# A change to a kernel

A Trainium2 kernel in raw Bass. Each change is traced through the code before it is run; then its result is given, and at the end why.

## The inputs

From the reference program:

~~~python
kernel_name = 'mk_gnn_preln_d2_gnn_r8_378f46'
~~~

The reference program's inputs, by name, type and shape:

~~~text
x: float32 [6250, 128]
src: int32 [200000]
dst: int32 [200000]
edge_attr_128: float32 [200000, 128]
L0_gnn_msg_W1: float32 [384, 128]
L0_gnn_msg_b1: float32 [128]
L0_gnn_msg_W2: float32 [128, 128]
L0_gnn_msg_b2: float32 [128]
L0_gnn_upd_W1: float32 [256, 128]
L0_gnn_upd_b1: float32 [128]
L0_gnn_upd_W2: float32 [128, 128]
L0_gnn_upd_b2: float32 [128]
L0_gnn_ln_gamma: float32 [128]
L0_gnn_ln_beta: float32 [128]
L1_gnn_W_l: float32 [128, 128]
L1_gnn_b_l: float32 [128]
L1_gnn_W_r: float32 [128, 128]
L1_gnn_b_r: float32 [128]
L1_gnn_att: float32 [4, 32]
L1_gnn_bias: float32 [128]
~~~

## The kernel

This version passes the check below. Parts that the changes do not touch are left out, as marked.

~~~python
from contextlib import ExitStack
import concourse.bass as bass
from concourse import mybir
F32 = mybir.dt.float32
BF16 = mybir.dt.bfloat16
I32 = mybir.dt.int32
I16 = mybir.dt.int16
ALU = mybir.AluOpType
ACT = mybir.ActivationFunctionType
P = 128
J = 4
EG = P * J
W = 32
H = 4
U = 8
NTB = 7
HALF = NTB * P // 2
BIG = 1.0e30
# ... lines 19 to 23 left out
SLOPE = 0.2
# ... lines 25 to 29 left out
def hold(eng, sem, count):
    if isinstance(count, int) and count <= 0:
        return
    eng.wait_ge(sem, count)
    if not isinstance(count, int):
        eng.sem_inc(GATES[str(eng.engine)], 1)
# ... lines 36 to 41 left out
        rnd = rnd - 1
# ... lines 43 to 47 left out
    for rnd in range(min(peel, full)):
# ... lines 49 to 55 left out
        last = full if rest else full - 1
# ... lines 57 to 68 left out
def gnn_program(nc, t):
    N = t["x"].shape[0]
    E = t["src"].shape[0]
# ... lines 72 to 76 left out
    NR = -(-E // (EG * U))
    G = NR * U
    NBLK = -(-G // P)
    while G % NBLK:
        NBLK += 1
    GB = G // NBLK
    LAST = N - (N // P) * P
# ... lines 84 to 86 left out
    k.NR, k.G, k.NBLK, k.GB, k.LAST = NR, G, NBLK, GB, LAST
    k.groups = -(-E // EG)
    k.tiles = -(-N // P)
# ... lines 90 to 93 left out
    with ExitStack() as ctx:
# ... lines 95 to 103 left out
        k.tab_l = dram("tab_l", [NP, P], F32)
        k.tab_r = dram("tab_r", [NP, P], F32)
        k.tab_r3 = dram("tab_r3", [NP, 3, P], BF16)
        k.tab_es = dram("tab_es", [H, NP], F32)
        k.dst_rows = dram("dst_rows", [G, EG], I16)
        k.X = sb("X", [P, NT, P], F32)
        k.HT = sb("HT", [P, NP + LEAD * P], F32)
        k.acc = sb("acc", [P, 2, NP], F32)
# ... lines 112 to 120 left out
        k.ident = sb("ident", [P, P], F32)
        k.ones = sb("ones", [P, P], F32)
# ... lines 123 to 135 left out
        k.eps = sb("eps", [P, 1], F32)
# ... lines 137 to 139 left out
        k.u1 = sb("u1", [P, 2, P], F32)
        k.u2 = sb("u2", [P, P], F32)
        k.wl = sb("wl", [P, P], F32)
        k.wr = sb("wr", [P, P], F32)
        k.wlr = sb("wlr", [P, 2, P], F32)
        k.w2u = sb("w2u", [P, P], F32)
        k.b2u = sb("b2u", [P, 1], F32)
        k.wsum = sb("wsum", [P, P], F32)
        k.ub2_bc = sb("ub2_bc", [P, P], F32)
# ... lines 149 to 151 left out
        k.gamma_bc = sb("gamma_bc", [P, P], F32)
        k.beta_bc = sb("beta_bc", [P, P], F32)
        k.blr_bc = sb("blr_bc", [P, 2, P], F32)
        k.ub1 = sb("ub1", [P, 1], F32)
        k.bl = sb("bl", [P, 1], F32)
        k.br = sb("br", [P, 1], F32)
        k.blr = sb("blr", [P, 1], F32)
        k.bias = sb("bias", [P, 1], F32)
# ... lines 160 to 162 left out
        k.att_wn = sb("att_wn", [P, P], F32)
        k.bank = [ctx.enter_context(nc.psum_tensor(f"bank{i}", [P, 512], F32)) for i in range(8)]
# ... lines 165 to 192 left out
def prelude(nc, t, k, ctx, sems, ring, xn, at, r1, spare, stats):
    E, G, GB, NBLK, NT = k.E, k.G, k.GB, k.NBLK, k.NT
# ... lines 195 to 226 left out
    def tiles(c):
        return slice(c * CH, c * CH + size(c))
    def wide(c):
        return slice(0, size(c) * P)
    def loaded(c):
        return next(n for n in range(len(cuts) - 1) if cuts[n + 1] > c * CH)
    n_x = [16 * ((min(b, nt) > a) + (bool(k.LAST) and a <= nt < b)) for a, b in zip(cuts, cuts[1:])]
    n_rows = 16 * (sum(1 for b in range(NBLK) if full > b * GB) + bool(rest))
# ... lines 235 to 338 left out
    def first_scalar(act):
# ... lines 340 to 342 left out
        for n in range(NC + 3):
# ... lines 344 to 351 left out
            if 0 <= n - 1 < NC:
# ... lines 353 to 355 left out
                for q in range(min(size(c), CH - 1)):
                    i = c * CH + q
                    last = act.activation(xn[c % 2][:, q, :], k.X[:, i, :], ACT.Identity, scale=rs[:, i:i + 1],
                                          bias=nm[:, i:i + 1])
# ... lines 360 to 375 left out
    def first_gpsimd(pool):
# ... lines 377 to 399 left out
        def scale(c):
# ... lines 401 to 491 left out
    def first_vector(dve, idx_ready):
        links = [0]
        def link(ins):
            links[0] += 1
            ins.then_inc(s["s_chain"], 1)
            dve.wait_ge(s["s_chain"], links[0])
# ... lines 498 to 506 left out
        for n in range(steps):
# ... lines 508 to 539 left out
            if 0 <= n - 1 < NC:
# ... lines 541 to 543 left out
                dve.scalar_tensor_tensor(out=nm[:, tiles(c)], in0=mv[:, tiles(c), 0], scalar=-1.0, in1=rs[:, tiles(c)],
                                         op0=ALU.mult, op1=ALU.mult).then_inc(s["a_nm"], 1)
# ... lines 546 to 596 left out
        for c in range(2):
            dve.wait_ge(s["a_bp"], c + 1)
            dve.tensor_tensor(bt[c][:, 0:early(c), :],
                              p_ab[c][:, 0:early(c) * P].rearrange("p (t d) -> p t d", d=P),
                              k.b1_bc[:].unsqueeze(1).to_broadcast([P, early(c), P]), ALU.add).then_inc(s["a_b"], 1)
        for c in range(2):
            dve.wait_ge(s["a_hi"], c + 1)
            dve.tensor_tensor(r1[c][:, 0:early(c), :], bt[c][:, 0:early(c), :], b3[c][:, 0:early(c), 0, :],
                              ALU.subtract).then_inc(s["a_r"], 1)
        for c in range(2):
            dve.wait_ge(s["a_mid"], c + 1)
            dve.tensor_tensor(b3[c][:, 0:early(c), 2, :], r1[c][:, 0:early(c), :], b3[c][:, 0:early(c), 1, :],
                              ALU.subtract).then_inc(s["a_lo"], 1)
# ... lines 610 to 633 left out
def stage_indices(dve, k, r, g, half):
    dve.tensor_copy(r.idx[half][:], k.src_t[:, bass.ds(g, U // 2), :]).then_inc(r.s_idx, 1)
def gather_rounds(pool, k, r, table, s_freed):
    def body(rnd, slots, _):
        for u in slots:
            g = rnd * U + u
            half, i = u // (U // 2), u % (U // 2)
# ... lines 641 to 652 left out
        self.groups = -(-k.E // EG)
# ... lines 654 to 661 left out
class Chain:
    def __init__(self, eng, sem, size, step):
        self.eng, self.sem, self.size, self.step, self.n = eng, sem, size, step, 0
    def link(self, ins):
        self.n += 1
        assert self.n <= self.size
        ins.then_inc(self.sem, 1)
        hold(self.eng, self.sem, self.step * self.size + self.n)
    def done(self):
# ... lines 671 to 683 left out
def general_hot(dve, k, hot, g, w):
    return dve.scalar_tensor_tensor(
        out=hot[:], in0=k.iota_w[:].unsqueeze(1).to_broadcast([P, J, W]), scalar=k.gen_base[:, bass.ds(w, 1)],
        in1=k.dst_t[:, bass.ds(g, 1), :].rearrange("p a j -> p (a j)").unsqueeze(2).to_broadcast([P, J, W]),
        op0=ALU.add, op1=ALU.is_equal)
def edges_mlp(nc, t, k):
    G, NR = k.G, k.NR
    ea = t["edge_attr_128"]
    full, rest = k.E // EG, k.E % EG
    with ExitStack() as ctx:
        sems = Sems(nc, ctx)
        r = edge_slots(ctx, nc, sems, "m", 2 * U)
# ... lines 696 to 702 stand in the diff
        attr_t = [sb(f"m_attr_t{q}", [P, EG], F32) for q in range(2)]
        hot_t = [sb(f"m_hot_t{q}", [P, EG], BF16) for q in range(2)]
        hot = [sb(f"m_hot{q}", [P, J, W], F32) for q in range(4)]
        pre = [sb(f"m_pre{q}", [P, EG], F32) for q in range(2)]
        hid = [sb(f"m_hid{q}", [P, J, P + 1], F32) for q in range(2)]
        part = [sb(f"m_part{q}", [P, P + 1], F32) for q in range(2)]
        p_attr, p_hid, p_sums = k.bank[0:2], k.bank[2:4], k.bank[4:6]
        p_part = [b[:, 0:P + 1] for b in p_sums]
        p_agg = [b[:, 2 * P:2 * P + 2 * W] for b in p_sums]
        p_t, p_y = k.bank[6], k.bank[7]
        tiles = sb("n_tiles", [P, 10, P], F32)
        hot_wide = hot[0][:].unsqueeze(1).rearrange("p a j w -> p a (j w)")
        tile_v, tile_u, tile_y, tile_t1, tile_hx, tile_zb, tile_zt, tile_r1 = (tiles[:, n] for n in range(8))
        tile_h, tile_hb, tile_ht, tile_b, tile_br, tile_t2 = tile_v, tile_v, tile_u, tile_y, tile_t1, tile_hx
        tile_rows = tiles[:, 8:10]
        tile_b3 = sb("n_b3", [P, 3, P], BF16)
        first_sync, store_early, first_scalar, first_gpsimd, first_tensor, first_vector = prelude(
            nc, t, k, ctx, sems, r.ring, [b[:].rearrange("p (t d) -> p t d", d=P) for b in attr_t],
            [b[:].rearrange("p (t d) -> p t d", d=P) for b in pre],
            [hid[1][:, :, 0:P], hot_wide],
            tiles[:].rearrange("p n d -> p (n d)"),
            hid[0][:].rearrange("p j d -> p (j d)")[:, 0:6 * k.NT])
        tile_r3 = sb("n_r3", [P, 3, P], BF16)
# ... lines 726 to 733 stand in the diff
            return bass.ds(b * P, P)
        def x_tile(b):
            return k.X[:, bass.ds(b, 1), :].rearrange("p a d -> p (a d)")
        def summed(b):
            return min((b + 1) * U + LATE, k.groups) if isinstance(b, int) else (b + 1) * U + LATE
        def lead(rnd):
            return None if isinstance(rnd, int) and rnd >= k.groups // U else rnd
        def pe_tile(pe, rnd, u):
            b, c, d = tile(rnd, 2), tile(rnd, 3), lead(rnd)
            if u == 4 and d is not None:
                hold(pe, s["n_hb"], d + 1)
                hold(pe, s["n_bb"], d)
                if b is not None:
                    hold(pe, s["n_ys"], b + 1)
                pe.matmul(p_y[:, 0:P], lhsT=tile_hb, rhs=k.w1[:, 1, :], start=True, stop=True).then_inc(s["n_bp"], 1)
            if u == 7 and d is not None:
                hold(pe, s["n_bb"], d + 1)
            if u == 0 and b is not None:
                hold(pe, s["m_agg"], summed(b))
                hold(pe, s["n_zb"], b)
                pe.matmul(p_t[:, 0:P], lhsT=k.u1[:, 0, :], rhs=k.HT[:, cols(b)], start=True, stop=False)
                pe.matmul(p_t[:, 0:P], lhsT=k.w2u[:], rhs=k.acc[:, 0, cols(b)], start=False, stop=True
                          ).then_inc(s["n_u"], 1)
            if u == 2 and b is not None:
                hold(pe, s["n_hx"], b + 1)
                hold(pe, s["n_ut"], b + 1)
                pe.matmul(p_y[:, 0:P], lhsT=tile_u, rhs=k.u2[:], start=True, stop=False)
                pe.matmul(p_y[:, 0:P], lhsT=tile_hx, rhs=k.ident[:], is_transpose=True, start=False,
# ... lines 762 to 768 stand in the diff
                hold(pe, s["n_mc"], b)
                pe.transpose(p_t[:, 0:P], tile_h, k.ident[:]).then_inc(s["n_hp"], 1)
            if u == 7 and b is not None:
                hold(pe, s["n_ht"], b + 1)
                pe.matmul(p_t[:, 0:P], lhsT=k.wlr[:, 0, :], rhs=tile_ht, start=True, stop=True)
                pe.matmul(p_t[:, P:2 * P], lhsT=k.wsum[:], rhs=tile_ht, start=True, stop=True)
                pe.matmul(p_y[:, 0:2 * P], lhsT=tile_ht, rhs=k.wlr[:].rearrange("p a d -> p (a d)"), start=True,
                          stop=True).then_inc(s["n_d"], 1)
        def act_tile(act, rnd, u):
            b, c, d = tile(rnd, 2), tile(rnd, 3), lead(rnd)
            if u == 3 and d is not None:
                if b is not None:
                    act.wait_ge(s["n_ut"], b + 1)
                after(act, s["n_bp"], d)
                act.activation(tile_hb, k.HT[:, bass.ds((d + LEAD) * P, P)], ACT.Copy).then_inc(s["n_hb"], 1)
            if u == 6 and d is not None:
                act.wait_ge(s["n_bb"], d + 1)
                after(act, s["n_bst"], 16 * d)
                act.activation(tile_b3[:, 0, :], tile_b, ACT.Copy).then_inc(s["n_bhi"], 1)
            if u == 7 and d is not None:
                act.wait_ge(s["n_br"], d + 1)
                act.activation(tile_b3[:, 1, :], tile_br, ACT.Copy).then_inc(s["n_bmid"], 1)
            if u == 1 and b is not None:
                act.activation(tile_hx, k.HT[:, cols(b)], ACT.Copy).then_inc(s["n_hx"], 1)
            if u == 1 and c is not None:
                act.wait_ge(s["n_d"], c + 1)
                act.activation(k.acc[:, 0, cols(c)], p_t[:, 0:P], ACT.Identity, bias=k.bl[:, 0:1])
                act.activation(tile_zb, p_t[:, P:2 * P], ACT.Identity, bias=k.blr[:, 0:1]).then_inc(s["n_zb"], 1)
                act.wait_ge(s["n_rows"], c + 1)
                after(act, s["n_rout"], 16 * c)
                act.activation(tile_r3[:, 0, :], tile_rows[:, 1, :], ACT.Copy).then_inc(s["n_hi"], 1)
            if u == 3 and c is not None:
                act.wait_ge(s["n_r1"], c + 1)
                act.activation(tile_r3[:, 1, :], tile_r1, ACT.Copy).then_inc(s["n_mid"], 1)
            if u == 4 and b is not None:
                act.wait_ge(s["n_var"], b + 1)
                act.activation(sd[:], mv[:, 1:2], ACT.Sqrt, bias=k.eps[:, 0:1]).then_inc(s["n_sd"], 1)
            if u == 5 and b is not None:
                act.wait_ge(s["n_var2"], b + 1)
                act.activation(sd2[:], mv2[:, 1:2], ACT.Sqrt, bias=k.eps[:, 0:1]).then_inc(s["n_sd2"], 1)
            if u == 5 and c is not None:
                act.wait_ge(s["n_m"], c + 1)
                act.activation(k.HT[:, cols(c)], p_t[:, 0:P], ACT.Copy).then_inc(s["n_mc"], 1)
            if u == 6 and b is not None:
                act.wait_ge(s["n_nm2"], b + 1)
                act.activation(tile_h, x_tile(b), ACT.Relu, scale=rs2[:, 0:1], bias=nm2[:, 0:1]
                               ).then_inc(s["n_h2"], 1)
            if u == 7 and b is not None:
                act.wait_ge(s["n_hp"], b + 1)
                act.activation(tile_ht, p_t[:, 0:P], ACT.Copy).then_inc(s["n_ht"], 1)
        def dve_tile(dve, rnd, u):
            b, c, d = tile(rnd, 2), tile(rnd, 3), lead(rnd)
            if u == 6 and d is not None:
                hold(dve, s["n_bhi"], d + 1)
                dve.tensor_tensor(tile_br, tile_b, tile_b3[:, 0, :], ALU.subtract).then_inc(s["n_br"], 1)
            if u == 7 and d is not None:
                hold(dve, s["n_bmid"], d + 1)
                dve.tensor_tensor(tile_b3[:, 2, :], tile_br, tile_b3[:, 1, :], ALU.subtract).then_inc(s["n_blo"], 1)
            if u == 2 and d is not None:
                dve.tensor_scalar(k.acc[:, :, bass.ds((d + 1) * P, P)], k.ones[:].unsqueeze(1).to_broadcast([P, 2, P]),
                                  0.0, None, ALU.mult).then_inc(s["n_clr"], 1)
            if u == 0 and c is not None:
                hold(dve, s["n_d"], c + 1)
                hold(dve, s["n_lout"], 16 * c)
                dve.tensor_tensor(tile_rows[:], p_y[:, 0:2 * P].rearrange("p (a d) -> p a d", a=2), k.blr_bc[:], ALU.add
                                  ).then_inc(s["n_rows"], 1)
            if u == 1 and b is not None:
                hold(dve, s["n_u"], b + 1)
                dve.scalar_tensor_tensor(out=tile_v, in0=k.acc[:, 1, cols(b)], scalar=k.b2u[:, 0:1], in1=p_t[:, 0:P],
                                         op0=ALU.mult, op1=ALU.add).then_inc(s["n_v"], 1)
                hold(dve, s["n_v"], b + 1)
                dve.tensor_scalar(tile_u, tile_v, k.ub1[:, 0:1], 0.0, ALU.add, ALU.max).then_inc(s["n_ut"], 1)
                dve.tensor_copy(k.acc[:, 1, cols(b)], k.ones[:])
            if u == 1 and c is not None:
                hold(dve, s["n_zb"], c + 1)
                dve.scalar_tensor_tensor(out=tile_zt, in0=tile_zb, scalar=SLOPE, in1=tile_zb, op0=ALU.mult,
                                         op1=ALU.max).then_inc(s["n_zt"], 1)
            if u == 2 and c is not None:
                hold(dve, s["n_hi"], c + 1)
                dve.tensor_tensor(tile_r1, tile_rows[:, 1, :], tile_r3[:, 0, :], ALU.subtract).then_inc(s["n_r1"], 1)
            if u == 3 and b is not None:
                hold(dve, s["n_y"], b + 1)
                dve.tensor_tensor(tile_y, p_y[:, 0:P], k.ub2_bc[:], ALU.add).then_inc(s["n_ys"], 1)
                hold(dve, s["n_ys"], b + 1)
                dve.bn_stats(st[:], tile_y).then_inc(s["n_st"], 1)
                hold(dve, s["n_st"], b + 1)
                dve.bn_aggr(mv[:], st[:]).then_inc(s["n_var"], 1)
                hold(dve, s["n_var"], b + 1)
                dve.scalar_tensor_tensor(out=tile_t1, in0=tile_y, scalar=mv[:, 0:1], in1=k.gamma_bc[:],
                                         op0=ALU.subtract, op1=ALU.mult).then_inc(s["n_t1"], 1)
            if u == 4 and b is not None:
                hold(dve, s["n_sd"], b + 1)
                dve.reciprocal(rs[:], sd[:]).then_inc(s["n_rs"], 1)
                hold(dve, s["n_rs"], b + 1)
                dve.scalar_tensor_tensor(out=tile_t2, in0=tile_t1, scalar=rs[:, 0:1], in1=k.beta_bc[:],
                                         op0=ALU.mult, op1=ALU.add).then_inc(s["n_t2"], 1)
                hold(dve, s["n_t2"], b + 1)
                dve.tensor_tensor(x_tile(b), x_tile(b), tile_t2, ALU.add).then_inc(s["n_x"], 1)
                hold(dve, s["n_x"], b + 1)
                dve.bn_stats(st2[:], x_tile(b)).then_inc(s["n_st2"], 1)
                hold(dve, s["n_st2"], b + 1)
                dve.bn_aggr(mv2[:], st2[:]).then_inc(s["n_var2"], 1)
            if u == 4 and c is not None:
                hold(dve, s["n_mid"], c + 1)
                dve.tensor_tensor(tile_r3[:, 2, :], tile_r1, tile_r3[:, 1, :], ALU.subtract).then_inc(s["n_lo"], 1)
            if u == 5 and b is not None:
                hold(dve, s["n_sd2"], b + 1)
                dve.reciprocal(rs2[:], sd2[:]).then_inc(s["n_rs2"], 1)
                hold(dve, s["n_rs2"], b + 1)
                dve.scalar_tensor_tensor(out=nm2[:], in0=mv2[:, 0:1], scalar=-1.0, in1=rs2[:], op0=ALU.mult,
                                         op1=ALU.mult).then_inc(s["n_nm2"], 1)
            if u == 5 and d is not None:
                hold(dve, s["n_bp"], d + 1)
                dve.tensor_tensor(tile_b, p_y[:, 0:P], k.b1_bc[:], ALU.add).then_inc(s["n_bb"], 1)
        def sp_left(sp, b):
            hold(sp, s["n_rows"], b + 1)
            sp.dma_start(k.tab_l[cols(b), :], tile_rows[:, 0, :]).then_inc(s["n_lout"], 16)
        def sp_right(sp, b):
            hold(sp, s["n_lo"], b + 1)
            sp.dma_start(k.tab_r3[cols(b), :, :], tile_r3[:]).then_inc(s["n_rout"], 16)
        def sp_ahead(sp, d):
# ... lines 890 to 896 stand in the diff
                sp.dma_start(attr[u][0:rest // J, :, :],
                             ea[g * EG:k.E, :].rearrange("(p j) d -> p j d", j=J)).then_inc(r.s_in[u], 16)
            else:
                sp.dma_start(attr[u][:], ea[bass.ds(g * EG, EG), :].rearrange("(p j) d -> p j d", j=J)
                             ).then_inc(r.s_in[u], 16)
            sp.dma_start(r.row[u][:], k.dst_rows[bass.ds(g, 1), :].to_broadcast([P, EG])).then_inc(r.s_in[u], 16)
        def load_targets(sp, g, u):
            n0 = sp.value_load(k.base_i[0:1, bass.ds(g, 1)], min_val=0, max_val=k.NP - W)
            sp.dma_start(r.win[u][:], k.tab_b3[bass.ds(n0, W), :, :].rearrange("w c d -> (w c) d")
                         ).then_inc(r.s_in[u], 16)
        n_in = 16 * 3
        gen = General(sems, k, "x", "in idx got attrp attr hp chain sum h hot aggp acc")
# ... lines 909 to 911 left out
        pre_b, pre_a, hid_g, hot_g = pre[0], pre[1], hid[0], hot[0]
# ... lines 913 to 949 left out
        def general_scalar(act):
            def group(g):
                hold(act, x["attrp"], g + 1)
                act.activation(attr_t[0][:], p_attr[0][:], ACT.Copy).then_inc(x["attr"], 1)
                hold(act, x["sum"], g + 1)
                act.activation(hid_g[:, :, 0:P], pre_b[:].rearrange("p (j d) -> p j d", d=P), ACT.Relu).then_inc(x["h"], 1)
            gen.each_group(act, group)
        def general_vector(dve):
            def group(g):
# ... lines 959 to 965 left out
                def window(w, step):
                    general_hot(dve, k, hot_g, g, w).then_inc(x["hot"], 1)
                    hold(dve, x["aggp"], step + 1)
                    cols = k.acc[:, :, bass.ds(w * W, W)]
                    dve.tensor_tensor(cols, cols, p_sums[0][:, 0:2 * W].rearrange("p (c w) -> p c w", c=2), ALU.add
                                      ).then_inc(x["acc"], 1)
# ... lines 972 to 974 left out
        with nc.Block() as block:
            @block.sync
            def _(sp):
                first_sync(sp)
                sp.wait_ge(k.s_flag, 1)
                with sp.If(is_fast(sp, k)):
                    def body(rnd, slots, _):
# ... lines 982 to 988 left out
                        for u in slots:
                            g = rnd * U + u
                            hold(sp, s["m_hp"], g + 1 - U)
                            load_edges(sp, g, u)
                            if u == 0:
                                if not (isinstance(rnd, int) and rnd < 2):
                                    sp_ahead(sp, rnd - 2)
                                    hold(sp, s["n_bst"], 16 * (rnd - 2))
                            load_targets(sp, g, u)
                            if not (isinstance(rnd, int) and rnd < 4):
                                if u == 2:
                                    sp_left(sp, rnd - 4)
# ... lines 1001 to 1012 stand in the diff
            @block.gpsimd
            def _(pool):
                first_gpsimd(pool)
                with pool.If(is_fast(pool, k)):
                    gather_rounds(pool, k, r, k.tab_a, s["m_sum"])
                with pool.Else():
                    general_gpsimd(pool)
            @block.tensor
            def _(pe):
                first_tensor(pe)
                with pe.If(is_fast(pe, k)):
                    def body(rnd, slots, tail):
                        for u in slots:
# ... lines 1026 to 1032 left out
                            if at := before(rnd, u, 1, tail):
# ... lines 1034 to 1043 left out
                                last.then_inc(s["m_hp"], 1)
                            if at := before(rnd, u, 2, tail):
                                g, q = at[0] * U + at[1], at[1]
                                hold(pe, s["m_h"], g + 1)
                                hold(pe, s["m_agg"], g - 1)
                                for j in range(J):
                                    last = pe.matmul(p_sums[q % 2][j * W:(j + 1) * W, 0:P + 1], lhsT=hot[q % 4][:, j, :],
                                                     rhs=hid[q % 2][:, j, :], start=True, stop=True,
                                                     tile_position=(0, j * W))
                                last.then_inc(s["m_partp"], 1)
                            if at := before(rnd, u, 3, tail):
                                g, q = at[0] * U + at[1], at[1]
                                hold(pe, s["m_part"], g + 1)
                                pe.matmul(p_agg[q % 2][:, 0:W], lhsT=part[q % 2][:, 0:P], rhs=k.diag_w[:],
                                          start=True, stop=True)
                                pe.matmul(p_agg[q % 2][:, W:2 * W], lhsT=part[q % 2][:, P:P + 1].to_broadcast([P, P]),
                                          rhs=k.diag_w[:], start=True, stop=True).then_inc(s["m_aggp"], 1)
                            if not tail:
                                pe_tile(pe, rnd, u)
# ... lines 1063 to 1068 stand in the diff
            @block.scalar
            def _(act):
                first_scalar(act)
                with act.If(is_fast(act, k)):
                    act.wait_ge(s["m_ones"], 1)
                    def body(rnd, slots, tail):
                        for u in slots:
                            if not tail:
# ... lines 1077 to 1079 left out
                                after(act, s["m_hp"], g - 1)
                                act.activation(attr_t[u % 2][:], p_attr[u % 2][:], ACT.Copy).then_inc(s["m_attr"], 1)
                            if at := before(rnd, u, 1, tail):
                                g, q = at[0] * U + at[1], at[1]
                                after(act, s["m_sum"], g + 1)
                                after(act, s["m_partp"], g - 1)
                                act.activation(hid[q % 2][:, :, 0:P], pre[q % 2][:].rearrange("p (j d) -> p j d", d=P),
                                               ACT.Relu).then_inc(s["m_h"], 1)
                            if at := before(rnd, u, 2, tail):
                                g, q = at[0] * U + at[1], at[1]
                                after(act, s["m_partp"], g + 1)
                                after(act, s["m_aggp"], g - 1)
                                act.activation(part[q % 2][:], p_part[q % 2], ACT.Copy
                                               ).then_inc(s["m_part"], 1)
# ... lines 1094 to 1099 stand in the diff
            def _(dve):
                def idx_ready(dve):
                    for half in range(2):
                        stage_indices(dve, k, r, half * (U // 2), half)
                first_vector(dve, idx_ready)
                for q in range(2):
                    last = dve.memset(hid[q][:, :, P:P + 1], 1.0)
                last.then_inc(s["m_ones"], 1)
                with dve.If(is_fast(dve, k)):
                    def body(rnd, slots, tail):
                        for u in slots:
                            if not tail:
                                g = rnd * U + u
                                hold(dve, r.s_in[u], n_in * (rnd + 1))
                                hold(dve, s["m_hp"], g - 1)
# ... lines 1115 to 1117 left out
                                dve.scalar_tensor_tensor(
# ... lines 1119 to 1121 left out
                                    .to_broadcast([P, J, W]), op0=ALU.add, op1=ALU.is_equal).then_inc(s["m_masks"], 1)
                            if at := before(rnd, u, 1, tail):
# ... lines 1124 to 1127 left out
                                dve.tensor_tensor(pre[q % 2][:], p_hid[q % 2][:],
                                                  r.got[q][:].rearrange("p j d -> p (j d)"), ALU.add).then_inc(s["m_sum"], 1)
                                if q % (U // 2) == U // 2 - 1:
                                    stage_indices(dve, k, r, g + 1 + U // 2, q // (U // 2))
                            if at := before(rnd, u, 3, tail):
# ... lines 1133 to 1135 left out
                                if u == 3 and not tail and lead(rnd) is not None:
                                    hold(dve, s["n_clr"], rnd + 1)
                                hold(dve, s["m_agg"], g)
                                dve.tensor_tensor(k.acc[:, :, bass.ds(n0, W)], k.acc[:, :, bass.ds(n0, W)],
                                                  p_agg[q % 2].rearrange("p (c w) -> p c w", c=2),
                                                  ALU.add).then_inc(s["m_agg"], 1)
                            if not tail:
                                dve_tile(dve, rnd, u)
# ... lines 1144 to 1149 stand in the diff
        sems.clear()
def nodes_middle(nc, t, k, sems):
    N2 = NTB * P
    halves = [slice(0, HALF), slice(HALF, N2)]
    with ExitStack() as ctx:
        s = sems.named("b_aggp b_agg b_up b_u b_updp b_y b_yt b_st b_var b_sd b_rs b_nm b_yn b_g b_bt b_x b_st2 "
                       "b_var2 b_sd2 b_rs2 b_nm2 b_h2 b_h2p b_h2t b_xp b_xr b_xl b_kept b_zb b_z b_esp b_es b_rp "
                       "b_lp b_lrow b_rrow b_hi b_r b_mid b_lo b_out")
        def sb(name, shape, dt=F32):
# ... lines 1159 to 1185 left out
        def both(buf, first):
# ... lines 1187 to 1189 left out
        with nc.Block() as block:
# ... lines 1191 to 1248 left out
            def _(act):
                with act.If(is_slow(act, k)):
                    def body(_, at_):
# ... lines 1252 to 1257 left out
                        if j is not None:
                            hold(act, s["b_var"], j + 1)
                            act.activation(sd[:], mv[:, :, 1], ACT.Sqrt, bias=k.eps[:, 0:1]).then_inc(s["b_sd"], 1)
# ... lines 1261 to 1265 left out
                        if j is not None:
                            hold(act, s["b_nm"], j + 1)
                            for q in range(NTB):
                                last = act.activation(yn[:, q, :], tile_of(2, q), ACT.Identity, scale=rs[:, q:q + 1],
                                                      bias=nm[:, q:q + 1])
                            last.then_inc(s["b_yn"], 1)
                        if l is not None:
                            hold(act, s["b_xp"], l + 1)
                            hold(act, s["b_kept"], l)
                            for b, cols in enumerate(halves):
                                last = act.activation(xrt[:, cols], k.bank[6 + b][:, 0:HALF], ACT.Identity,
                                                      bias=k.br[:, 0:1])
                            last.then_inc(s["b_xr"], 1)
                            for b, cols in enumerate(halves):
                                last = act.activation(xlt[:, cols], k.bank[4 + b][:, 0:HALF], ACT.Identity,
                                                      bias=k.bl[:, 0:1])
                            last.then_inc(s["b_xl"], 1)
                        if j is not None:
                            hold(act, s["b_var2"], j + 1)
                            act.activation(sd2[:], mv2[:, :, 1], ACT.Sqrt, bias=k.eps[:, 0:1]).then_inc(s["b_sd2"], 1)
# ... lines 1286 to 1291 left out
                        if j is not None:
                            hold(act, s["b_nm2"], j + 1)
                            hold(act, s["b_h2p"], j)
                            for q in range(NTB):
                                last = act.activation(h2[:, q, :], k.X[:, bass.ds(j * NTB + q, 1), :], ACT.Relu,
                                                      scale=rs2[:, q:q + 1], bias=nm2[:, q:q + 1])
# ... lines 1298 to 1401 left out
def edges_attention(nc, t, k, sems):
    G, NR = k.G, k.NR
    with ExitStack() as ctx:
# ... lines 1405 to 1438 left out
        def act_den(act, b, done=0):
# ... lines 1440 to 1514 left out
        def general_tensor(pe):
            def group(g):
                hold(pe, y["got"], 16 * 2 * J * (g + 1))
                for j in range(J):
                    for v in range(2):
                        last = pe.matmul(p_z[0][:, j * P:(j + 1) * P], lhsT=got[v][:, j, :], rhs=k.ident[:],
                                         is_transpose=True, start=(v == 0), stop=(v == 1))
# ... lines 1522 to 1626 left out
        with nc.Block() as block:
# ... lines 1628 to 1653 left out
            def _(pe):
                with pe.If(is_fast(pe, k)):
                    def body(rnd, slots, tail):
                        for u in slots:
# ... lines 1658 to 1665 left out
                            if at := before(rnd, u, 1, tail):
# ... lines 1667 to 1671 left out
                                for j in range(J):
# ... lines 1673 to 1675 left out
                                    last = pe.matmul(p_z[q % 2][:, e], lhsT=r.got[q][:, j, :], rhs=k.ident[:],
                                                     is_transpose=True, start=False, stop=True)
# ... lines 1678 to 1707 left out
            def _(act):
                act.wait_ge(s["t_tiny"], 1)
                with act.If(is_fast(act, k)):
                    def body(rnd, slots, tail):
                        for u in slots:
# ... lines 1713 to 1724 left out
                            if at := before(rnd, u, 3, tail):
# ... lines 1726 to 1728 left out
                                act.activation(a_row[q % 2][:], logit[q % 2][:], ACT.Exp, scale=-1.0,
                                               bias=den_max[q % 4][:, 1:2], accum_out=den_max[q % 4][:, 0:1]
# ... lines 1731 to 1736 left out
                            if at := before(rnd, u, 1, tail):
# ... lines 1738 to 1740 left out
                                act.activation(pen[q % 4][:], hot_t[q % 2][:], ACT.Identity, bias=big[:, 0:1],
                                               scale=-BIG).then_inc(s["t_pen"], 1)
# ... lines 1743 to 1755 left out
            def _(dve):
                dve.memset(tiny[:], TINY).then_inc(s["t_tiny"], 1)
                with dve.If(is_fast(dve, k)):
# ... lines 1759 to 1761 left out
                    def body(rnd, slots, tail):
                        for u in slots:
# ... lines 1764 to 1781 left out
                            if at := before(rnd, u, 3, tail):
# ... lines 1783 to 1786 left out
                                dve.tensor_tensor_reduce(out=logit[q % 2][:], in0=p_e[q % 2][:], in1=pen[q % 4][:],
                                                         scale=1.0, scalar=3.0e38, op0=ALU.add, op1=ALU.min,
# ... lines 1789 to 1858 left out
~~~

## The check

Each version is built for the chip and then run in the instruction-level simulator with its race detector on. The run must end, and the outputs must be finite and agree with the reference within bounds. A version can fail by a data race, a semaphore race, a deadlock, NaN or inf, wrong values, a read of memory that it has not written, or a refusal by the build. The simulator fills memory that was never written with NaN and refuses most reads of bytes that still belong to an earlier tile.

## Change 1, to the kernel above

~~~diff
--- before.py
+++ after.py
@@ -696,7 +696,7 @@
         s = sems.named("m_masks m_ones m_attrp m_attr m_hp m_sum m_h m_partp m_part m_aggp m_agg "
                        "n_hx n_u n_v n_ut n_y n_ys n_st n_var n_t1 n_sd n_rs n_t2 n_x n_st2 n_var2 n_sd2 n_rs2 n_nm2 n_h2 "
                        "n_hp n_ht n_d n_zb n_rows n_hi n_zt n_m n_mc n_r1 n_mid n_lo n_lout n_rout n_hb n_bp n_bb n_bhi "
-                       "n_br n_bmid n_blo n_bst n_clr")
+                       "n_br n_bmid n_blo n_bst n_clr n_dt n_al")
         def sb(name, shape, dt):
             return ctx.enter_context(nc.sbuf_tensor(name, shape, dt))
         attr = [r.ring[:, U + u] for u in range(U)]
@@ -726,8 +726,138 @@
         st, st2 = sb("n_st", [P, 6], F32), sb("n_st2", [P, 6], F32)
         mv, mv2 = sb("n_mv", [P, 2], F32), sb("n_mv2", [P, 2], F32)
         sd, sd2, rs, rs2, nm2 = (sb("n_" + n, [P, 1], F32) for n in ("sd", "sd2", "rs", "rs2", "nm2"))
+        alone = k.tiles - 2
+        both = slice(alone * P, k.tiles * P)
+        pair_v, pair_u = (pre[0][:, n * 2 * P:(n + 1) * 2 * P] for n in range(2))
+        pair_hx, pair_ht = (pre[1][:, n * 2 * P:(n + 1) * 2 * P] for n in range(2))
+        pair_y, pair_t1 = (hid[0][:, 2 * n:2 * n + 2, 0:P] for n in range(2))
+        pair_t2, pair_h = (hid[1][:, 2 * n:2 * n + 2, 0:P] for n in range(2))
+        pair_rows = attr_t[0][:].rearrange("p (t a d) -> p t a d", t=2, a=2)
+        pair_zb, pair_zt = (attr_t[1][:, n * 2 * P:(n + 1) * 2 * P] for n in range(2))
+        pair_r1 = tiles[:, 8:10]
+        pair_r3 = attr[0].bitcast(BF16).rearrange("p j d -> p (j d)")[:, 0:6 * P].rearrange("p (t c d) -> p t c d", t=2, c=3)
+        small = hot[0][:].rearrange("p j w -> p (j w)")
+        pair_st, pair_st2 = (small[:, n * 12:(n + 1) * 12].rearrange("p (t n) -> p t n", t=2) for n in range(2))
+        pair_mv, pair_mv2 = (small[:, 24 + n * 4:28 + n * 4].rearrange("p (t n) -> p t n", t=2) for n in range(2))
+        pair_sd, pair_sd2, pair_rs, pair_rs2, pair_nm2 = (small[:, 32 + n * 2:34 + n * 2] for n in range(5))
+        pair_x = k.X[:, alone:k.tiles, :]
+        def half(q):
+            return slice(q * P, (q + 1) * P)
+        def pe_pair(pe):
+            pe.wait_ge(s["m_agg"], k.groups)
+            pe.wait_ge(s["n_mc"], alone)
+            pe.wait_ge(s["n_rows"], alone)
+            pe.matmul(p_t[:, 0:2 * P], lhsT=k.u1[:, 0, :], rhs=k.HT[:, both], start=True, stop=False)
+            pe.matmul(p_t[:, 0:2 * P], lhsT=k.w2u[:], rhs=k.acc[:, 0, both], start=False, stop=True
+                      ).then_inc(s["n_u"], 1)
+            pe.wait_ge(s["n_hx"], alone + 1)
+            pe.wait_ge(s["n_ut"], alone + 1)
+            for q in range(2):
+                pe.matmul(p_y[:, half(q)], lhsT=pair_u[:, half(q)], rhs=k.u2[:], start=True, stop=False)
+                last = pe.matmul(p_y[:, half(q)], lhsT=pair_hx[:, half(q)], rhs=k.ident[:], is_transpose=True,
+                                 start=False, stop=True)
+            last.then_inc(s["n_y"], 1)
+            pe.wait_ge(s["n_h2"], alone + 1)
+            for q in range(2):
+                last = pe.transpose(p_t[:, half(q)], pair_h[:, q, :], k.ident[:])
+            last.then_inc(s["n_hp"], 1)
+            pe.wait_ge(s["n_ht"], alone + 1)
+            for q in range(2):
+                last = pe.matmul(p_y[:, q * 2 * P:(q + 1) * 2 * P], lhsT=pair_ht[:, half(q)],
+                                 rhs=k.wlr[:].rearrange("p a d -> p (a d)"), start=True, stop=True)
+            last.then_inc(s["n_d"], 1)
+            pe.matmul(p_t[:, 0:2 * P], lhsT=k.wlr[:, 0, :], rhs=pair_ht, start=True, stop=True)
+            pe.matmul(p_t[:, 2 * P:4 * P], lhsT=k.wsum[:], rhs=pair_ht, start=True, stop=True).then_inc(s["n_dt"], 1)
+            pe.wait_ge(s["n_zt"], alone + 1)
+            pe.matmul(p_t[:, 0:2 * P], lhsT=k.att_wn[:], rhs=pair_zt, start=True, stop=True).then_inc(s["n_m"], 1)
+        def act_pair(act):
+            act.wait_ge(s["m_sum"], k.groups)
+            act.activation(pair_hx, k.HT[:, both], ACT.Copy).then_inc(s["n_hx"], 1)
+            act.wait_ge(s["n_var"], alone + 1)
+            act.activation(pair_sd, pair_mv[:, :, 1], ACT.Sqrt, bias=k.eps[:, 0:1]).then_inc(s["n_sd"], 1)
+            act.wait_ge(s["n_var2"], alone + 1)
+            act.activation(pair_sd2, pair_mv2[:, :, 1], ACT.Sqrt, bias=k.eps[:, 0:1]).then_inc(s["n_sd2"], 1)
+            act.wait_ge(s["n_nm2"], alone + 1)
+            for q in range(2):
+                last = act.activation(pair_h[:, q, :], pair_x[:, q, :], ACT.Relu, scale=pair_rs2[:, q:q + 1],
+                                      bias=pair_nm2[:, q:q + 1])
+            last.then_inc(s["n_h2"], 1)
+            act.wait_ge(s["n_hp"], alone + 1)
+            act.activation(pair_ht, p_t[:, 0:2 * P], ACT.Copy).then_inc(s["n_ht"], 1)
+            act.wait_ge(s["n_dt"], 1)
+            act.activation(pair_zb, p_t[:, 2 * P:4 * P], ACT.Identity, bias=k.blr[:, 0:1]).then_inc(s["n_zb"], 1)
+            act.activation(k.acc[:, 0, both], p_t[:, 0:2 * P], ACT.Identity, bias=k.bl[:, 0:1]).then_inc(s["n_al"], 1)
+            act.wait_ge(s["n_rows"], alone + 1)
+            act.activation(pair_r3[:, :, 0, :], pair_rows[:, :, 1, :], ACT.Copy).then_inc(s["n_hi"], 1)
+            act.wait_ge(s["n_r1"], alone + 1)
+            act.activation(pair_r3[:, :, 1, :], pair_r1, ACT.Copy).then_inc(s["n_mid"], 1)
+            act.wait_ge(s["n_m"], alone + 1)
+            act.activation(k.HT[:, both], p_t[:, 0:2 * P], ACT.Copy).then_inc(s["n_mc"], 1)
+        def dve_pair(dve):
+            def link(ins, done):
+                ins.then_inc(s[done], 1)
+                dve.wait_ge(s[done], alone + 1)
+            def wide(vec):
+                return vec[:].unsqueeze(1).to_broadcast([P, 2, P])
+            dve.wait_ge(s["n_u"], alone + 1)
+            dve.wait_ge(s["m_h"], k.groups)
+            link(dve.scalar_tensor_tensor(out=pair_v, in0=k.acc[:, 1, both], scalar=k.b2u[:, 0:1], in1=p_t[:, 0:2 * P],
+                                          op0=ALU.mult, op1=ALU.add), "n_v")
+            dve.tensor_scalar(pair_u, pair_v, k.ub1[:, 0:1], 0.0, ALU.add, ALU.max).then_inc(s["n_ut"], 1)
+            dve.tensor_copy(k.acc[:, 1, both].rearrange("p (t d) -> p t d", d=P), wide(k.ones))
+            dve.wait_ge(s["n_y"], alone + 1)
+            dve.wait_ge(s["m_partp"], k.groups)
+            link(dve.tensor_tensor(pair_y, p_y[:, 0:2 * P].rearrange("p (t d) -> p t d", d=P), wide(k.ub2_bc), ALU.add),
+                 "n_ys")
+            for q in range(2):
+                last = dve.bn_stats(pair_st[:, q, :], pair_y[:, q, :])
+            link(last, "n_st")
+            for q in range(2):
+                last = dve.bn_aggr(pair_mv[:, q, :], pair_st[:, q, :])
+            link(last, "n_var")
+            for q in range(2):
+                last = dve.scalar_tensor_tensor(out=pair_t1[:, q, :], in0=pair_y[:, q, :], scalar=pair_mv[:, q, 0:1],
+                                                in1=k.gamma_bc[:], op0=ALU.subtract, op1=ALU.mult)
+            last.then_inc(s["n_t1"], 1)
+            dve.wait_ge(s["n_sd"], alone + 1)
+            link(dve.reciprocal(pair_rs, pair_sd), "n_rs")
+            dve.wait_ge(s["n_t1"], alone + 1)
+            for q in range(2):
+                last = dve.scalar_tensor_tensor(out=pair_t2[:, q, :], in0=pair_t1[:, q, :], scalar=pair_rs[:, q:q + 1],
+                                                in1=k.beta_bc[:], op0=ALU.mult, op1=ALU.add)
+            link(last, "n_t2")
+            link(dve.tensor_tensor(pair_x, pair_x, pair_t2, ALU.add), "n_x")
+            for q in range(2):
+                last = dve.bn_stats(pair_st2[:, q, :], pair_x[:, q, :])
+            link(last, "n_st2")
+            for q in range(2):
+                last = dve.bn_aggr(pair_mv2[:, q, :], pair_st2[:, q, :])
+            link(last, "n_var2")
+            dve.wait_ge(s["n_sd2"], alone + 1)
+            link(dve.reciprocal(pair_rs2, pair_sd2), "n_rs2")
+            dve.scalar_tensor_tensor(out=pair_nm2, in0=pair_mv2[:, :, 0], scalar=-1.0, in1=pair_rs2, op0=ALU.mult,
+                                     op1=ALU.mult).then_inc(s["n_nm2"], 1)
+            dve.wait_ge(s["n_d"], alone + 1)
+            dve.wait_ge(s["m_hp"], k.groups)
+            dve.tensor_tensor(pair_rows, p_y[:].rearrange("p (t a d) -> p t a d", t=2, a=2),
+                              k.blr_bc[:].unsqueeze(1).to_broadcast([P, 2, 2, P]), ALU.add).then_inc(s["n_rows"], 1)
+            dve.wait_ge(s["n_zb"], alone + 1)
+            dve.scalar_tensor_tensor(out=pair_zt, in0=pair_zb, scalar=SLOPE, in1=pair_zb, op0=ALU.mult, op1=ALU.max
+                                     ).then_inc(s["n_zt"], 1)
+            dve.wait_ge(s["n_hi"], alone + 1)
+            dve.wait_ge(s["n_lout"], 16 * alone)
+            dve.tensor_tensor(pair_r1, pair_rows[:, :, 1, :], pair_r3[:, :, 0, :], ALU.subtract).then_inc(s["n_r1"], 1)
+            dve.wait_ge(s["n_mid"], alone + 1)
+            dve.tensor_tensor(pair_r3[:, :, 2, :], pair_r1, pair_r3[:, :, 1, :], ALU.subtract).then_inc(s["n_lo"], 1)
+        def sp_pair(sp):
+            sp.wait_ge(s["n_rows"], alone + 1)
+            sp.dma_start(k.tab_l[both, :].rearrange("(t p) d -> p t d", p=P), pair_rows[:, :, 0, :]
+                         ).then_inc(s["n_lout"], 16)
+            sp.wait_ge(s["n_lo"], alone + 1)
+            sp.dma_start(k.tab_r3[both, :, :].rearrange("(t p) c d -> p t c d", p=P), pair_r3
+                         ).then_inc(s["n_rout"], 16)
         def tile(rnd, lag):
-            if isinstance(rnd, int) and not 0 <= rnd - lag < k.tiles:
+            if isinstance(rnd, int) and not 0 <= rnd - lag < alone:
                 return None
             return rnd - lag
         def cols(b):
@@ -762,7 +892,7 @@
                           stop=True).then_inc(s["n_y"], 1)
             if u == 3 and c is not None:
                 hold(pe, s["n_zt"], c + 1)
-                hold(pe, s["n_v"], min(c + 2, k.tiles) if isinstance(c, int) else c + 2)
+                hold(pe, s["n_v"], min(c + 2, alone) if isinstance(c, int) else c + 2)
                 pe.matmul(p_t[:, 0:P], lhsT=k.att_wn[:], rhs=tile_zt, start=True, stop=True).then_inc(s["n_m"], 1)
             if u == 6 and b is not None:
                 hold(pe, s["n_h2"], b + 1)
@@ -890,7 +1020,7 @@
             hold(sp, s["n_blo"], d + 1)
             sp.dma_start(k.tab_b3[bass.ds((d + LEAD) * P, P), :, :], tile_b3[:]).then_inc(s["n_bst"], 16)
         def rest_slots():
-            for v in range(NR * U - 1, (k.tiles + 4) * U):
+            for v in range(NR * U - 1, (alone + 3) * U):
                 yield v // U, v % U
         def load_edges(sp, g, u):
             if isinstance(g, int) and g == full:
@@ -1001,12 +1131,13 @@
                                 if u == 6:
                                     sp_right(sp, rnd - 4)
                     rounds(sp, k.groups, body, 0, 4)
-                    for b in range(NR - 4, k.tiles):
+                    for b in range(NR - 4, alone):
                         sp_left(sp, b)
                         sp_right(sp, b)
+                    sp_pair(sp)
                     sp.wait_ge(s["n_bst"], 16 * (k.groups // U - 1))
-                    sp.wait_ge(s["n_lout"], 16 * k.tiles)
-                    sp.wait_ge(s["n_rout"], 16 * k.tiles)
+                    sp.wait_ge(s["n_lout"], 16 * (alone + 1))
+                    sp.wait_ge(s["n_rout"], 16 * (alone + 1))
                 with sp.Else():
                     k.general_rows[2](sp)
                     general_sync(sp)
@@ -1063,6 +1194,7 @@
                     rounds(pe, k.groups, body, 3, 3)
                     for rnd, u in rest_slots():
                         pe_tile(pe, rnd, u)
+                    pe_pair(pe)
                 with pe.Else():
                     k.general_rows[0](pe)
                     general_tensor(pe)
@@ -1094,6 +1226,7 @@
                     rounds(act, k.groups, body, 2, 4)
                     for rnd, u in rest_slots():
                         act_tile(act, rnd, u)
+                    act_pair(act)
                 with act.Else():
                     general_scalar(act)
             @block.vector
@@ -1144,6 +1277,7 @@
                     rounds(dve, k.groups, body, 3, 4)
                     for rnd, u in rest_slots():
                         dve_tile(dve, rnd, u)
+                    dve_pair(dve)
                 with dve.Else():
                     k.general_rows[1](dve)
                     general_vector(dve)
~~~

### Trace

1. The diff, hunk by hunk.
 - `sems.named` gains `n_dt` and `n_al`.
 - `alone = k.tiles - 2`. New views cover `pre`, `hid`, `attr_t`, `attr[0]`, `hot[0]` and `tiles[:, 8:10]`. New functions `pe_pair`, `act_pair`, `dve_pair` and `sp_pair` handle the last two tiles together, in banks 6 (`p_t`) and 7 (`p_y`).
 - `tile()` stops at `alone`, and the `n_v` hold is capped at `alone`.
 - `rest_slots` ends at `(alone + 3) * U`.
 - The SP tail loops to `alone`, then calls `sp_pair`. Its last waits become `16 * (alone + 1)`.
 - PE, ACT and DVE each call their pair function after the rest slots.

2. Do the rest slots still finish tile `alone - 1`? Lag 3 gives c = alone-1 at rnd = alone+2, and the last round yielded is (alone+3)-1 = alone+2. It is covered. The cap on `n_v` matters at c = alone-1: `n_v` reaches alone from the single tiles, so min(alone+1, alone) = alone is reachable. Each stage semaphore stands at alone before the pair, and every pair wait on alone+1 asks for one more increment.

3. Entry of `pe_pair`. It waits `m_agg` at groups, `n_mc` at alone and `n_rows` at alone. `n_mc` marks ACT's last read of `p_t` for tile alone-1, and ACT's `n_zb` read comes earlier in its FIFO. `n_rows` marks DVE's last read of `p_y`. The first writes of both banks are therefore ordered.

4. Is the flag use on `p_y` sound? For q=0 the matmul `start=True` writes columns 0-127, and the fp32 transpose with `start=False` adds there. For q=1 `start=True` clears the bank's bits, but half 0 is already complete and its data stays. Half 1 then accumulates on its own bits, so the values are right. Later `p_y[:, q*2P:(q+1)*2P]` covers 512 fp32 columns, exactly one bank.

5. Scratch reuse.
 - `pair_v` and `pair_u` lie on `pre[0]`. DVE waits `m_h` at groups, so ACT has finished reading.
 - `pair_hx` on `pre[1]` is written by ACT after `m_sum` at groups; its readers in the edge loop are ACT's own, and ACT has also waited `m_partp` at groups, behind PE's wait on `m_h`.
 - `pair_y` and `pair_t1` on `hid[0]`, `pair_t2` and `pair_h` on `hid[1]`, and the small statistics on `hot[0]` follow `m_partp` at groups.
 - `pair_rows` on `attr_t[0]` follows `m_hp` at groups. `pair_zb` on `attr_t[1]` follows `n_dt`, which is behind PE's edge matmuls.
 - `pair_r3` needs 6*128 = 768 bf16, and `attr[0]` holds 4*128*4 = 2048 bytes, or 1024 bf16. It is written after `n_rows`, long after PE's last reads.

6. DVE read-after-write. `link` waits after v, y, stats, aggr, rs, t2, x, st2, var2 and rs2. `pair_t1` is waited through `n_t1`. `pair_u` is read only by PE after `n_ut`. The ones copy into `acc[:, 1, both]` follows the linked `pair_v`, its reader. For the two-instruction loops the last increment covers the first on a FIFO engine.

7. Deadlock? n_u → v → ut with hx → y → var → sd → rs → t2 → x → var2 → sd2 → nm2 → h2 → hp → ht → d and dt → rows and zb → zt → m → mc. ACT reaches `n_rows` after al, and DVE gives `n_rows` before it waits `n_zb`. No cycle appears. `n_al` is incremented once and has to be traced for its waits.

8. Now the third use of `p_t` in `pe_pair`. PE writes `p_t[:, 0:2P]` and `p_t[:, 2P:4P]`, then increments `n_dt`. ACT waits `n_dt` and issues two reads:
 - `act.activation(pair_zb, p_t[:, 2 * P:4 * P], ...)`, incrementing `n_zb`;
 - then `act.activation(k.acc[:, 0, both], p_t[:, 0:2 * P], ...)`, incrementing `n_al`.
 DVE waits `n_zb` at alone+1, computes `pair_zt` and increments `n_zt`. PE waits only `n_zt` at alone+1 and issues `pe.matmul(p_t[:, 0:2 * P], lhsT=k.att_wn[:], rhs=pair_zt, start=True, stop=True)`.

9. Does anything order the acc activation before that matmul? In the single-tile code the acc copy comes first and the zb copy second, and `n_zb` sits on the second. On ACT's FIFO it thus covers both reads. Here the order is swapped, so `n_zb` fires when the zb copy ends, with the acc read still to run. The acc read's own mark is `n_al`. The printed lines contain no wait on it, and the diff introduces the name. DVE's other waits before zt, the last of them `n_d` and `m_hp`, are none of them after the acc read.

10. Size of the window. ACT's acc copy of 256 columns takes about 186 + 213 ns by the Trainium skill's ScalarE page (more for the pointer bias), less some overlap with its neighbour. DVE's zt over 256 fp32 takes roughly 330 to 420 ns. The matmul can arrive as the read runs, in the same columns of bank 6. It is a write after read with no order, and the skill's PSUM page makes TensorE writing while ScalarE reads one bank and quadrant a collision. The overwritten values would be xl^T for the last two tiles.

11. The remaining places: `n_lout`. DVE waits `16 * alone` before writing `tiles[:, 8:10]`. SP's pair-left DMA adds to the same semaphore after `n_rows`, and DVE's rows write does not first wait on `n_lout`. The DMAs of tile alone-1 and of the pair may both be in flight, so 16*alone can be met by a mix. The skill's DMA page warns of exactly this sharing. It is a second, weaker fault: in time, the older DMA was issued a whole pair chain earlier.

12. `n_rout` is waited only at its total at the end. `sp_pair` views `tab_l[both]` as p t d against `pair_rows[:, :, 0, :]` [P, 2, P], so the shapes agree. `pair_r3` [P, 2, 3, P] matches as well. The final HT copy waits `n_m`, after PE's and ACT's reads of HT.

13. Weighing. The build looks fine and no cycle is seen. The unordered pair on `p_t[:, 0:2P]`, ACT's acc read against PE's `n_m` matmul, exists on every schedule. The mixed `n_lout` wait is a possible semaphore race whose report is less certain. The forecast is a data race on bank 6.

Verdict before the run: it fails with a data race (chance of passing: 6 in 100).

### Result

The version failed with a data race.

~~~text
PsumBankConflict: PSUM bank conflict (core 0): PE WRITE(bank6) and the earlier Activation READ(bank6) both use PSUM bank 6, partitions 0-31, and nothing orders them: the earlier instruction is Activation instruction #1877 and engine PE is only synchronized with Activation instructions through #1876.
Prior Instruction I-4084 : ACT Activation out=[dt.float32@acc_set+6016:[[12608, 128], [1, 256]]] in=[dt.float32@bank6_set:[[512, 128], [1, 256]], dt.float32@bl_set:[[1, 128], [1, 1]], 1, 0] func=ActivationFunctionType.Identity  update:S[n_al]++1
Current Instruction I-3147 :  PE Matmult wait:S[n_zt]>=48 out=[dt.float32@bank6_set:[[512, 128], [1, 256]]] in=[dt.float32@m_attr_t1_set+256:[[512, 128], [1, 256]], dt.float32@att_wn_set:[[128, 128], [1, 128]]] start_tensor_calc=True stop_tensor_calc=True tile_size=(128, 128) tile_position=(0, 0)  update:S[n_m]++1
~~~

## Trying a fix

Steps 8 and 9 found it: Activation #1877 is the `n_al` read of bank 6, `n_zb` covers only #1876, and PE's `n_zt>=48` matmul inherits that. PE must wait on `n_al`. Step 11's mixed `n_lout` wait belongs before the `n_rows` increment that releases the pair's DMA.

~~~diff
--- before.py
+++ after.py
@@ -770,4 +770,5 @@
             pe.matmul(p_t[:, 2 * P:4 * P], lhsT=k.wsum[:], rhs=pair_ht, start=True, stop=True).then_inc(s["n_dt"], 1)
             pe.wait_ge(s["n_zt"], alone + 1)
+            pe.wait_ge(s["n_al"], 1)
             pe.matmul(p_t[:, 0:2 * P], lhsT=k.att_wn[:], rhs=pair_zt, start=True, stop=True).then_inc(s["n_m"], 1)
         def act_pair(act):
@@ -840,4 +841,5 @@
             dve.wait_ge(s["n_d"], alone + 1)
             dve.wait_ge(s["m_hp"], k.groups)
+            dve.wait_ge(s["n_lout"], 16 * alone)
             dve.tensor_tensor(pair_rows, p_y[:].rearrange("p (t a d) -> p t a d", t=2, a=2),
                               k.blr_bc[:].unsqueeze(1).to_broadcast([P, 2, 2, P]), ALU.add).then_inc(s["n_rows"], 1)
@@ -846,5 +848,4 @@
                                      ).then_inc(s["n_zt"], 1)
             dve.wait_ge(s["n_hi"], alone + 1)
-            dve.wait_ge(s["n_lout"], 16 * alone)
             dve.tensor_tensor(pair_r1, pair_rows[:, :, 1, :], pair_r3[:, :, 0, :], ALU.subtract).then_inc(s["n_r1"], 1)
             dve.wait_ge(s["n_mid"], alone + 1)
~~~

`n_al` rises once, right after `n_dt`, so PE's wait for 1 orders the bank 6 read and closes no cycle. With the `n_lout` wait ahead of `n_rows`, the pair's left DMA comes after that wait, and the counted DMAs need only earlier rows. The buffers reused by the pair appear covered by their waits. The main risk is a hidden fault in left-out lines or in the pair's views. Chance of passing: 87 in 100.

The patched version passed the check.

The run confirms that the patched version is clean in the simulator; it was not run on a chip. The `n_al` wait cures the bank 6 fault and keeps the swapped reads and the paired tiles. It gives up any overlap of the acc read with the `att_wn` matmul. The moved `n_lout` wait also holds back the `pair_rows` write. No run tested that hunk alone, so its need is not proven by a run.

## Why change 1 failed

The deciding rule, from the message and the Trainium skill's PSUM page: TensorE writing and ScalarE reading one bank and quadrant must be ordered, and an increment covers only reads up to its own. In `act_tile` the acc copy stands before the zb copy, so `n_zb` covered both. A chip can be harmed: the page gives `PSUM_COLLISION` and wrong read data, and a late read would take the new matmul's values. How often the window is hit there is not run.

The trace in hindsight. The forecast was right: step 9 decided it, and the message names the pair it predicted.

Step 12 is false: "`n_rout` is waited only at its total at the end". `act_tile` also has `after(act, s["n_rout"], 16 * c)`; the body of `after` is left out.

Step 11's second fault is not settled by the message. By the rule for counted waits it is a race: the pair's left DMA is ordered neither after the wait for `16 * alone` nor after the increments which that wait counts. The patched version places the wait ahead of the `n_rows` increment that releases this DMA. Step 10's timing is an estimate, not run.

To carry over. When a change swaps two reads of one PSUM bank, or gives each its own semaphore, check that the next writer of the bank is ordered after every one of those reads. The wait may be direct or pass through other engines, and may rest on the increment of the last read or of a later compute instruction in the same queue. An increment on the earlier read does not cover a later one.
